# A change to a kernel

A Trainium2 kernel in raw Bass. Each change is traced through the code before it is run; then its result is given, and at the end why.

## The inputs

From the reference program:

~~~python
kernel_name = 'mk_flamingo_gated_d4_seqx_r8_6d53f1'
~~~

The reference program's inputs, by name, type and shape:

~~~text
x: float32 [16, 256, 128]
ctx_1024: float32 [16, 64, 128]
mask_Bx1xSxS2_ik1: int32 [16, 1, 256, 64]
g_xattn: float32 [4]
g_ffn: float32 [4]
L0_xattn_WQ: float32 [16, 128, 64]
L0_xattn_WK: float32 [16, 128, 64]
L0_xattn_WV: float32 [16, 128, 64]
L0_xattn_WO: float32 [1024, 128]
L0_ffn_weight: float32 [128, 128]
L0_ffn_bias: float32 [128]
L0_ffn_delta_w: float32 [128, 4]
L0_ffn_delta_act: float32 [1]
L1_xattn_Wv: float32 [8, 8]
L1_xattn_Wk: float32 [8, 8]
L1_xattn_Wq: float32 [8, 8]
L1_ffn_proj: float32 [128, 16]
L1_ffn_C1: float32 [16, 64]
L1_ffn_Win1: float32 [129, 64]
L1_ffn_Wout1: float32 [512, 64]
L1_ffn_C2: float32 [16, 64]
L1_ffn_Win2: float32 [513, 64]
L1_ffn_Wout2: float32 [128, 64]
L2_xattn_w_sim: float32 [384]
L2_xattn_b_sim: float32 [1]
L2_xattn_W_qv: float32 [512, 128]
L2_xattn_b_qv: float32 [128]
L2_ffn_input_ids: int32 [2, 64]
L2_ffn_gate_w: float32 [16, 128]
L2_ffn_gate_b: float32 [16]
L2_ffn_w13: float32 [16, 128, 128]
L2_ffn_w2: float32 [16, 128, 64]
L2_ffn_w13_s: float32 [128, 128]
L2_ffn_w2_s: float32 [128, 64]
L3_xattn_Wq: float32 [128, 128]
L3_xattn_bq: float32 [128]
L3_xattn_Wk: float32 [128, 128]
L3_xattn_bk: float32 [128]
L3_xattn_Wv: float32 [128, 128]
L3_xattn_bv: float32 [128]
L3_xattn_Wp: float32 [128, 128]
L3_xattn_bp: float32 [128]
L3_ffn_Wg: float32 [128, 8]
L3_ffn_W_in: float32 [8, 128, 512]
L3_ffn_W_out: float32 [8, 256, 128]
~~~

## The kernel

This version passes the check below. Parts that the changes do not touch are left out, as marked.

~~~python
import concourse.bass as bass
from concourse import mybir
from contextlib import ExitStack
class Steps:
    def __init__(self, eng, sem):
        self.eng, self.sem, self.n, self.base = eng, sem, 0, 0
    def __call__(self, ins):
        ins.then_inc(self.sem, 1)
        self.n += 1
        self.eng.wait_ge(self.sem, self.base + self.n)
    def loop(self, start, end, per, body):
        before = self.n
# ... lines 13 to 17 left out
def flamingo_stack(nc, A, out):
# ... lines 19 to 22 left out
    B, S, D, T = 16, 256, 128, 64
# ... lines 24 to 38 left out
    with ctx:
# ... lines 40 to 47 left out
        stats = sb("stats", [128, NT, 6])
# ... lines 49 to 90 left out
        psum = ctx.enter_context(nc.psum_tensor("bank", [128, 8 * 512], f32))
        bank = [psum[:, 512 * i:512 * (i + 1)] for i in range(8)]
# ... lines 93 to 111 left out
        class Narrow:
            def __init__(self):
                self.xn, self.xT, self.xT_evac = sem("n_xn"), sem("n_xT"), sem("n_xT_evac")
                self.nat, self.free, self.split = sem("n_nat"), sem("n_free"), sem("n_split")
# ... lines 116 to 151 left out
        k3 = type("L3Routing", (), {name: sem(f"k_{name}") for name in (
            "root", "marked", "ranks", "slots", "softmax", "scaled", "numbered", "normed", "added")})
# ... lines 154 to 220 left out
        NB3 = len(ROUTED3)
        TOTALS = slice(TOP3 * NE3 * ROUTED3[-1][1], TOP3 * NE3 * ROUTED3[-1][1] + NE3)
        SECONDS = [sum(16 * n for _, n in ROUTED3[i % 2:i + 1:2]) for i in range(NB3)]
# ... lines 224 to 360 left out
        def _(pe):
# ... lines 362 to 409 left out
            def attention0(s, G):
                def to_features(b):
                    pe.wait_ge(s.xn, b + 1)
                    if b:
                        pe.wait_ge(s.xT_evac, b)
                    if b == 3:
                        pe.wait_ge(kernel0_evac, 9)
                    if b > 6:
                        pe.wait_ge(q_xT_evac, b - 6)
                    for j in range(2):
                        mm = nc.tensor.transpose(bank[6][:, j * 128:(j + 1) * 128], xn[:, 0, j], ident[:, :])
                    mm.then_inc(s.xT, 1)
# ... lines 422 to 445 left out
                def values(b):
                    for r in (1, 0):
                        if b and r == 0:
                            pe.wait_ge(s.o_read, 2 * b)
                        for par in range(2):
                            mm = nc.tensor.matmul(bank[4 + r][64 * par:64 * par + 64, :], ctxT[:, b * T:(b + 1) * T],
                                                  wvo[:, par, 4 * r:4 * r + 4], start=True, stop=True)
                        mm.then_inc(s.v, 1)
# ... lines 454 to 469 left out
                to_features(0)
# ... lines 471 to 478 left out
                to_features(1)
# ... lines 480 to 490 left out
                for b in range(B):
                    values(b)
# ... lines 493 to 507 left out
                    if b + 2 < B:
                        to_features(b + 2)
# ... lines 510 to 524 left out
            def narrow_attention(L, s, G, down2=None):
# ... lines 526 to 528 left out
                def to_features(b):
                    pe.wait_ge(s.xn, t0 + b + 1)
                    if b and not wide:
                        pe.wait_ge(s.xT_evac, t0 + b)
                    if b and wide:
                        pe.wait_ge(s.q_evac, b)
                    if b > 3 and wide:
                        pe.wait_ge(s.p_read, b - 3)
                    if b == 2 and wide:
                        pe.wait_ge(e.o_read, NG)
                    dst = bank[7 if wide and b < 2 else 6]
                    for j in range(2):
                        mm = nc.tensor.transpose(dst[:, j * 128:(j + 1) * 128], xn[:, b % 2, j], ident[:, :])
                    if b >= B - AHEAD and not wide:
                        mm = nc.tensor.transpose(dst[:, 3 * 128:4 * 128], ahead[b % 4], ident[:, :])
                    mm.then_inc(s.xT, 1)
# ... lines 545 to 583 left out
                def maxima_transposes(b):
                    pe.wait_ge(s.split, t0 + b + 1)
# ... lines 586 to 603 left out
                def values(b):
                    if wide:
                        pe.wait_ge(s.free, 2 * t0 + 2 * b + 2)
                    elif b:
                        pe.wait_ge(s.exp, 2 * b - 1)
                    for j in range(2 if wide else 0):
                        nc.tensor.matmul(bank[5][:, 128 + j * NE3:128 + (j + 1) * NE3], xnT[:, b % 2, j * 128:(j + 1) * 128],
                                         wg3, start=True, stop=True)
                    for a in range(2):
                        mm = nc.tensor.matmul(bank[5 if wide else 0][64 * a:64 * a + 64, 0:128], ctxT[:, b * T:(b + 1) * T], wblk[:, 2],
                                              start=True, stop=True)
                    mm.then_inc(s.v, 1)
# ... lines 616 to 647 left out
                    pairs = TOP3 * NE3
                    view = dst[:, 0:pairs * n].rearrange("p (k e t) -> p k e t", k=TOP3, e=NE3)
                    nc.tensor.matmul(view, tri[:, :], marks, start=True, stop=False, skip_group_check=True)
                    for t in range(n - 1):
                        nc.tensor.matmul(view[:, :, :, t + 1:n], onesb[:, :],
                                         marks[:, :, :, t:t + 1].broadcast_to([128, TOP3, NE3, n - 1 - t]),
                                         start=False, stop=i == 0 and t == n - 2, skip_group_check=True)
                    if i:
                        nc.tensor.matmul(dst[:, 0:pairs * n].rearrange("p (c t) -> p c t", t=n), onesb[:, :],
                                         counts[:, (i - 1) % 2].unsqueeze(2).broadcast_to([128, pairs, n]),
                                         start=False, stop=True, skip_group_check=True)
                    nc.tensor.matmul(dst[:, pairs * n:pairs * n + NE3], onesb[:, :], counts[:, i % 2, 0:NE3], start=True, stop=True,
                                     skip_group_check=True).then_inc(k3.ranks, 1)
                def projected(b):
                    pe.wait_ge(s.yT_evac, b + 1)
                    if b:
                        ranks(b - 1, bank[6][:, 400:440])
                    projection(b)
                def last_projections():
                    pe.wait_ge(s.yT_evac, B - 1)
                    pe.wait_ge(s.p_read, B - 2)
                    projection(B - 2)
                    output_tokens(B - 1)
                    ranks(NB3 - 3, bank[3][:, 0:40])
                    output_features(B - 1)
                    pe.wait_ge(s.yT_evac, B)
                    projection(B - 1)
                    ranks(NB3 - 2, bank[2][:, 0:40])
                    ranks(NB3 - 1, bank[1][:, 0:40])
                def layer1():
                    to_features(1)
                    values(0)
                    natural(0, 1)
                    turned(0)
                    for b in range(B):
                        maxima_transposes(b)
                        if b + 1 < B:
                            natural(b + 1, 0)
                        shift(b)
                        if b:
                            output_tokens(b - 1)
                        if b + 2 < B:
                            to_features(b + 2)
                        if b + 1 < B:
                            values(b + 1)
                            natural(b + 1, 1)
                        if b == B - 1:
                            pe.wait_ge(s.free, 2 * B)
                            warm_array(6, 4)
                        weighted(b)
                        if b + 1 < B:
                            turned(b + 1)
                    warm_array(2, 4)
                    output_tokens(B - 1)
                def layer3():
                    last = NC2 * NG - LAG
                    to_features(0)
                    down2(last)
                    queries(0)
                    down2(last + 1)
                    pe.wait_ge(e.used, NC2 * NG)
                    natural(0, 0)
                    to_features(1)
                    down2(last + 2)
                    natural(0, 1)
                    queries(1)
                    turned(0)
                    down2(last + 3)
                    maxima_transposes(0)
                    values(0)
                    shift(0)
                    for b in range(B):
                        if b:
# ... lines 721 to 731 stand in the diff
                            queries(b + 2)
                        if b + 1 < B:
                            turned(b + 1)
                        if b and b < B - 1:
                            output_features(b - 1)
                        if b + 1 < B:
                            values(b + 1)
                            maxima_transposes(b + 1)
                        if b and b < B - 1:
                            projected(b - 1)
                        if b + 1 < B:
                            shift(b + 1)
                    last_projections()
                if wide:
                    layer3()
                else:
                    layer1()
            def similarity_row():
                pe.wait_ge(dma_w[0], len(early) * 16)
                pe.wait_ge(m.g2, 1)
                for n in range(2):
                    nc.tensor.matmul(bank[3 + n][0:96, :], w2x.rearrange("p k e -> p (k e)"), ctxT[:, n * 512:(n + 1) * 512],
                                     start=True, stop=True).then_inc(m.rb, 1)
            def similarity_values(n):
                dst = bank[5 + n]
                for k in range(4):
                    g = 4 * n + k
                    nc.tensor.matmul(dst[:, k * 128:(k + 1) * 128], ctxT[:, 2 * g * T:2 * (g + 1) * T], wqv[:, 1],
                                     start=k == 0, stop=False)
                nc.tensor.matmul(dst.rearrange("p (a k d) -> p a k d", a=1, k=4), ones[:, :],
                                 rows[:, ROW_QV:ROW_QV + 1, :].unsqueeze(2).broadcast_to([1, 1, 4, D]),
                                 start=False, stop=True).then_inc(m.u, 1)
            def quantised_ffn():
                half_transposes(HALVED - 1, 1)
                similarity_row()
                half_products(HALVED - 1, 1)
                similarity_values(0)
                similarity_values(1)
                def attention_features():
                    pe.wait_ge(narrow.xn, 1)
                    for j in range(2):
                        mm = nc.tensor.transpose(bank[6][:, j * 128:(j + 1) * 128], xn[:, 0, j], ident[:, :])
                    mm.then_inc(narrow.xT, 1)
                def attention_scores():
                    pe.wait_ge(narrow.xT_evac, 1)
                    pe.wait_ge(g_built, B)
                    pe.wait_ge(masked, 8)
                    halves = [slice(64 * k, 64 * k + 64) for k in range(2)]
                    for k in range(2):
                        nc.tensor.matmul(bank[4 + k], xnT[halves[k], 1, 0:128], g1[halves[k], 0, :], start=True, stop=False)
                    for k in range(2):
                        mm = nc.tensor.matmul(bank[4 + k], notmask[halves[k], 0, 0:128], negI[halves[k], :],
                                              start=False, stop=True)
                    mm.then_inc(narrow.nat, 1)
                def transposes(g):
                    pe.wait_ge(q_done, 2 * g + 2)
                    for j in range(TPG):
                        mm = nc.tensor.transpose(bank[0][:, j * 128:(j + 1) * 128], xn[:, 1, j], ident[:, :])
                    mm.then_inc(q_xT, 1)
                def products(g):
                    pe.wait_ge(q_xT_evac, turned_to(g))
                    if g > HALVED:
                        pe.wait_ge(q_o_read, turned_to(g) - 1)
                    for j in range(TPG):
                        mm = nc.tensor.matmul(bank[1][:, j * 128:(j + 1) * 128], xnT[:, 0, j * 128:(j + 1) * 128], wq0T[:, :],
                                              start=True, stop=True)
                    mm.then_inc(q_o, 1)
                transposes(NG - 2)
                pe.wait_ge(m.u_evac, 2)
                attention_features()
                products(NG - 2)
                attention_scores()
# ... lines 804 to 1164 left out
        def _(act):
# ... lines 1166 to 1210 left out
            def attention0(s):
# ... lines 1212 to 1221 left out
                def feature_evac(b):
                    act.wait_ge(s.xT, b + 1)
                    nc.scalar.copy(xnT[:, 0, 0:S], bank[6][:, 0:S]).then_inc(s.xT_evac, 1)
# ... lines 1225 to 1245 left out
                feature_evac(0)
# ... lines 1247 to 1253 left out
                feature_evac(1)
                for n in range(H + 5, H + 7):
                    layer0_key(n)
                maxima_evac(0)
                for n in range(H + 7, H + 9):
                    layer0_key(n)
                exponentials(0)
                for n in range(H + 9, 2 * H):
                    layer0_key(n)
                for n in range(4):
                    layer1_key(n)
                for b in range(B):
                    if b:
                        exponentials(b)
                    for n, r in enumerate((1, 0)):
                        act.wait_ge(s.v, 2 * b + n + 1)
                        nc.scalar.copy(vals[:, 4 * r:4 * r + 4], bank[4 + r][:, :].rearrange("p (c d) -> p c d", c=4)) \
                            .then_inc(s.v_evac, 1)
                    if b + 2 < B:
                        norms(b + 2)
                    if b == 1:
                        weights_evac()
                    if b > 2 and b % 2:
                        ffn_norms((b - 3) // 2)
                    if b > 7 and b % 2 == 0:
                        masks((b - 8) // 2)
                    if b > 4:
                        half_evac(*divmod(b - 5, 2))
                    turned_evac(b, 0)
                    turned_evac(b, 1)
                    if b + 2 < B:
                        feature_evac(b + 2)
                    turned_evac(b, 2)
                    if b + 1 < B:
                        maxima_evac(b + 1)
                    turned_evac(b, 3)
            def narrow_attention(L, s, scale):
                wide, t0 = L == 3, 0 if L == 1 else B
                def feature_evac(b):
                    act.wait_ge(s.xT, t0 + b + 1)
                    cp = nc.scalar.copy(xnT[:, (b if wide else b + 1) % 2, 0:S], bank[7 if wide and b < 2 else 6][:, 0:S])
                    if b >= B - AHEAD and not wide:
                        t = b - (B - AHEAD)
                        cp = nc.scalar.copy(xnT_all[:, t * 128:(t + 1) * 128], bank[6][:, 3 * 128:4 * 128])
                    cp.then_inc(s.xT_evac, 1)
                def query_evac(b):
                    act.wait_ge(s.q, b + 1)
                    nc.scalar.activation(qT[:, b % 2], bank[7][:, S:2 * S] if b < 2 else bank[6][:, 0:S], ACT.Identity,
                                         bias=colb[:, COL_BQ:COL_BQ + 1]).then_inc(s.q_evac, 1)
                def maxima_evac(b):
                    act.wait_ge(s.nmT, t0 + b + 1)
                    nmT = bank[4][:, 0:128] if wide else bank[6][:, S:S + 128]
                    cp = nc.scalar.copy(msplitT[:, :], nmT.bitcast(bf16))
                    if not wide and b + 1 >= B - AHEAD and b + 1 < B:
                        cp = nc.scalar.copy(lg[:, b + 1 - (B - AHEAD), 0:E1], bank[6][:, 3 * 128:3 * 128 + E1])
                    cp.then_inc(s.nmT_evac, 1)
                def exponentials(b):
                    act.wait_ge(s.shifted, t0 + b + 1)
                    for half in range(2):
                        nc.scalar.activation(pT[:, 2 * half:2 * half + 2].rearrange("p i c s -> p (i c s)"),
                                             psum[:, 1024 * half:1024 * (half + 1)], ACT.Exp, scale=scale).then_inc(s.exp, 1)
                def output_evac(b):
                    act.wait_ge(s.o, t0 + b + 1)
                    nc.scalar.copy(oF.rearrange("p c s -> p (c s)"), bank[7]).then_inc(s.o_evac, 1)
                def turned_evac(b):
                    act.wait_ge(s.yT, b + 1)
                    nc.scalar.copy(xnT[:, 1, S:2 * S], bank[TURNED_AT[b]][:, S:2 * S]).then_inc(s.yT_evac, 1)
                for b in range(2):
                    if b or wide:
                        feature_evac(b)
                    if b == 0:
                        nc.scalar.activation(warm[:, 1:2], ones[0:1, 0:1], ACT.Exp)
                    if wide:
                        query_evac(b)
                maxima_evac(0)
                if wide:
# ... lines 1330 to 1341 stand in the diff
                    if b + 1 < B:
                        maxima_evac(b + 1)
                if wide:
                    turned_evac(B - 1)
                    act.wait_ge(k3.softmax, 1)
                    nc.scalar.activation(pr, pr, ACT.Exp).then_inc(k3.softmax, 1)
            def similarity_row():
                for n in range(2):
                    act.wait_ge(m.rb, n + 1)
                    nc.scalar.activation(rb[:, n * 512:(n + 1) * 512], bank[3 + n][0:96, :], ACT.Identity,
                                         bias=colb[0:96, COL_BSIM:COL_BSIM + 1]).then_inc(m.rb_evac, 1)
            def similarity_values(n):
                act.wait_ge(m.u, n + 1)
                nc.scalar.copy(u2[:, 4 * n:4 * n + 4], bank[5 + n][:, :].rearrange("p (g d) -> p g d", g=4)) \
                    .then_inc(m.u_evac, 1)
            def quantised_ffn():
                half_evac(HALVED - 1, 1)
                similarity_row()
                similarity_values(0)
                similarity_values(1)
                ffn_norms(NG - 1)
                act.wait_ge(q_xT, turned_to(NG - 2))
                nc.scalar.copy(xnT[:, 0], bank[0][:, :]).then_inc(q_xT_evac, 1)
                act.wait_ge(narrow.xT, 1)
                nc.scalar.copy(xnT[:, 1, 0:S], bank[6][:, 0:S]).then_inc(narrow.xT_evac, 1)
                act.wait_ge(q_xT, turned_to(NG - 1))
                nc.scalar.copy(xnT[:, 0], bank[0][:, :]).then_inc(q_xT_evac, 1)
            def mumoe(first_similar):
                def norms(g):
                    act.wait_ge(front_sems.xT, max(g - FA - 1, 1))
                    for j in range(TPG):
                        t = TPG * g + j
                        ins = nc.scalar.activation(xn[:, g % 2, j], x[:, t], ACT.Identity, bias=lnt[:, 2, t:t + 1],
                                                   scale=rstd[:, t:t + 1])
                    ins.then_inc(front_sems.xn, 1)
                def gate_evac(g):
                    act.wait_ge(r_aT, g + 1)
                    nc.scalar.copy(aT, bank[0][0:48, :]).then_inc(r_aT_evac, 1)
                def rank_gates(g, k):
                    act.wait_ge(r_g, g + 1)
                    nc.scalar.copy((g1s, g2s)[k], bank[1 + k][:, :]).then_inc(r_g_evac, 1)
                def feature_evac(g):
                    act.wait_ge(front_sems.xT, g - FA + 1)
                    nc.scalar.copy(xnT_all[:, g * GW:(g + 1) * GW], bank[4 + g % 2 if g < NG - 1 else 7][:, :]) \
                        .then_inc(front_sems.xT_evac, 1)
                def logit_evac(g):
                    act.wait_ge(front_sems.lg, g - FA + 1)
                    nc.scalar.copy(lg[:, TPG * g:TPG * g + TPG, 0:E1], bank[6 + g % 2 if g < NG - 1 else 6][:, 0:TPG * E1]
                                   .rearrange("p (j e) -> p j e", j=TPG)).then_inc(front_sems.lg_evac, 1)
                def delta_roots(q):
                    tiles = slice(q * NT // 4, (q + 1) * NT // 4)
                    act.wait_ge(ent_delta, q + 1)
                    nc.scalar.activation(et2[:, tiles], et1[:, tiles], ACT.Sqrt).then_inc(ent_sqrt, 1)
                def turn(g, first=False, last=False):
                    for c in range(4):
                        act.wait_ge(r_h, 2 * g + c // 2 + 1)
                        nc.scalar.activation(hT[:, c], bank[4 + c % 2][:, :], ACT.Gelu).then_inc(r_h_evac, 1)
                        if c == 1:
                            if not first:
                                act.wait_ge(r_z2s, g)
                            else:
                                logit_evac(NG - 2)
                            rank_gates(g, 1)
                            if first:
                                feature_evac(NG - 1)
                            if not last:
                                gate_evac(g + 1)
                            else:
                                first_similar()
                    if first:
                        logit_evac(NG - 1)
                    if not last:
                        rank_gates(g + 1, 0)
                nc.scalar.activation(warm[:, 2:3], ones[0:1, 0:1], ACT.Sqrt)
                act.wait_ge(r_xn, 1)
                feature_evac(FA)
# ... lines 1418 to 1420 left out
                feature_evac(FA + 1)
                feature_evac(FA + 2)
# ... lines 1423 to 1426 left out
                feature_evac(FA + 3)
# ... lines 1428 to 1430 left out
                feature_evac(NG - 2)
# ... lines 1432 to 1567 left out
        def _(pool):
# ... lines 1569 to 1591 left out
            def attention_norms(n, s):
# ... lines 1593 to 1595 left out
                for b in range(1 if n == 1 else 0, B):
# ... lines 1597 to 1602 left out
                    if n == 1 and b in (B - AHEAD, B - AHEAD + TPG):
                        first = b - (B - AHEAD)
                        pool.wait_ge(s.split, first // 2 + 5)
# ... lines 1606 to 1784 left out
            def to_slots(i, first):
                if not first:
                    pool.wait_ge(k3.slots, i + 1)
# ... lines 1788 to 1813 left out
            pool.wait_ge(narrow.split, 15)
# ... lines 1815 to 1829 left out
            for n in range(2 * (B - 6), 2 * NB3):
# ... lines 1831 to 1833 left out
        def _(dve):
# ... lines 1835 to 1957 left out
            def attention0(s):
                def maxima(b):
                    for j in range(2):
                        dve.wait_ge(s.scores, 2 * b + j + 1)
                        ins = nc.vector.tensor_reduce(nmax[:, j], psum[:, 1024 * j:1024 * (j + 1)].rearrange(
                            "p (h t) -> p h t", t=T), AX.X, MAX, negate=True)
                    step(ins)
                def split(b):
                    both = nmax.rearrange("p j (h k) -> p (j h) k", k=8)
                    parts = msplit[:, 0].rearrange("p (n e) -> p n e", e=32)
                    step(nc.vector.tensor_copy(parts[:, :, 0:8], both))
                    tensor_tensor(parts[:, :, 8:16], both, parts[:, :, 0:8], SUB).then_inc(s.nmax, 1)
# ... lines 1970 to 1989 left out
                maxima(0)
                split(0)
                dve.wait_ge(tables_done, 1)
                quantised_weights()
                for b in range(B):
                    normalised(b, 0)
                    normalised(b, 1)
                    if b + 1 < B:
                        maxima(b + 1)
                        split(b + 1)
# ... lines 2000 to 2009 left out
            def narrow_attention(L, s, last_output):
# ... lines 2011 to 2013 left out
                def maxima(b, j):
                    dve.wait_ge(s.nat, 2 * t0 + 2 * b + j + 1)
                    nc.vector.tensor_reduce(nmax[:, j], psum[:, 2048:3072].rearrange("p (h t) -> p h t", t=T),
                                            AX.X, MAX, negate=True).then_inc(s.free, 1)
                def split(b):
                    dve.wait_ge(s.free, 2 * t0 + 2 * b + 2)
                    both = nmax.rearrange("p j (i h) -> p (j i) h", h=4)
                    parts = msplit.rearrange("p j (i e) -> p (j i) e", e=32)
                    step(nc.vector.tensor_copy(parts[:, :, 0:4], both))
                    tensor_tensor(parts[:, :, 4:8], both, parts[:, :, 0:4], SUB).then_inc(s.split, 1)
                def values(b):
                    dve.wait_ge(s.v, t0 + b + 1)
                    for j in range(2 if wide else 0):
                        t = 2 * b + j
                        stt(lg[:, t, 0:NE3], bank[5][:, 128 + j * NE3:128 + (j + 1) * NE3], spread3[:, t:t + 1], gate_bias, MUL, ADD)
                    v = bank[5 if wide else 0][:, 0:128].rearrange("p (k a d) -> p a k d", k=8, a=2)
                    for a in range(2):
                        rows_a = slice(64 * a, 64 * a + 64)
                        dst = vz[rows_a, b % 2, :, 9 * a:9 * a + HD]
                        if wide:
                            bias = vbias3[rows_a, :].rearrange("p (k a d) -> p a k d", k=8, a=2)
                            ins = tensor_tensor(dst, v[rows_a, a], bias[:, a], ADD)
                        else:
                            ins = nc.vector.tensor_copy(dst, v[rows_a, a])
                    ins.then_inc(s.v_evac, 1)
                def output(b):
                    dve.wait_ge(s.oT, t0 + b + 1)
                    o = bank[7].rearrange("p (k e) -> p k e", e=32)[:, :, 0:18].rearrange("p k (a e) -> p k a e", a=2)
                    sums = rsum.rearrange("p j h -> p (j h)")[:, 0:32].rearrange("p (k a) -> p k a", a=2)
                    step(nc.vector.reciprocal(sums, o[:, :, :, HD]))
                    tensor_tensor(y.rearrange("p j (k a d) -> p (j k) a d", a=2, d=HD), o[:, :, :, 0:HD],
                                  sums.unsqueeze(3).broadcast_to([128, 16, 2, HD]), MUL).then_inc(s.y, 1)
# ... lines 2046 to 2050 left out
                def projected(b):
                    dve.wait_ge(s.p, b + 1)
                    dve.wait_ge(biased, NG + b + 1)
                    dve.wait_ge(s.v_evac, t0 + b + 1)
                    tiles, both = slice(2 * b, 2 * b + 2), bank[PROJECTED_AT[b]][:, 0:2 * PX].rearrange("p (j c) -> p j c", j=2)
                    step(tensor_tensor(lg[:, tiles, 0:NE3], lg[:, tiles, 0:NE3], both[:, :, D:PX], ADD))
                    stt(x[:, tiles], both[:, :, 0:D], tg[:, 3:4], x[:, tiles], MUL, ADD).then_inc(s.p_read, 1)
                    dve.wait_ge(s.p_read, b + 1)
                    token_statistics(2 * b, 2)
                def moments(b):
                    for t in (2 * b, 2 * b + 1):
                        nc.vector.bn_aggr(xw[:, t, MEAN:VAR + 1], stats[:, t])
# ... lines 2063 to 2067 left out
                def choices(c):
                    for t in (2 * c, 2 * c + 1):
                        ins = nc.vector.max(mx83[:, t], lg[:, t, 0:NE3])
                    step(ins)
                    for t in (2 * c, 2 * c + 1):
                        ins = nc.vector.max_index(ix83[:, t], mx83[:, t], lg[:, t, 0:NE3])
                    step(ins)
                def mark(i):
                    start, n = ROUTED3[i]
                    tiles = slice(start, start + n)
                    per_expert = [128, TOP3, NE3, n]
                    step(nc.vector.tensor_copy(idx2[:, :, tiles], ix83[:, tiles, 0:TOP3].rearrange("p t k -> p k t")))
                    number = kconst[:, 2, 0:NE3].unsqueeze(1).unsqueeze(3).broadcast_to(per_expert)
                    step(tensor_tensor(onehot[:, :, :, tiles], idx2[:, :, tiles].unsqueeze(2).broadcast_to(per_expert),
                                       number, ALU.is_equal))
                    if i:
                        dve.wait_ge(k3.ranks, i)
                    marks = onehot[:, :, :, 0:start + n].rearrange("p k e t -> p (k e) t")
                    with nc.allow_low_precision(reason="counts up to NT are exact in bfloat16"):
                        nc.vector.tensor_reduce(counts[:, i % 2], marks, AX.X, ADD).then_inc(k3.marked, 1)
                def take_ranks(i, src):
                    dve.wait_ge(k3.ranks, i + 1)
                    width = TOP3 * NE3 * ROUTED3[i][1] + NE3
                    step(nc.vector.tensor_copy(rank[:, 0:width], src[:, 0:width]))
                def slots(i):
                    start, n = ROUTED3[i]
                    tiles, pairs = slice(start, start + n), TOP3 * NE3
                    wide = lambda v: v.unsqueeze(v.ndim).broadcast_to(list(v.shape) + [n])
                    r = rank[:, 0:pairs * n].rearrange("p (k e t) -> p k e t", k=TOP3, e=NE3)
                    held, at = kept[:, :, :, 0:n], place[:, :, :, 0:n]
                    tensor_tensor(at[:, 0], r[:, 0], wide(origin[:, 0]), ADD)
                    tensor_tensor(at[:, 1], wide(origin[:, 1]), r[:, 1], SUB)
                    step(tensor_scalar(room[:, 1], rank[:, pairs * n:pairs * n + NE3], -1.0, float(CAP3), MUL, ADD))
                    step(tensor_tensor(held, r, wide(room), ALU.is_lt))
                    step(tensor_tensor(held, held, onehot[:, :, :, tiles], MUL))
                    step(tensor_tensor(held, held, at, MUL))
                    step(nc.vector.tensor_reduce(packed[:, :, 0:n], held.rearrange("p k e t -> p k t e"), AX.X, ADD))
                    step(tensor_scalar(slots3[:, :, tiles], packed[:, :, 0:n], float(NOWHERE), None, ADD))
                    nc.vector.drain().then_inc(k3.slots, 1)
                def layer1():
                    middle, rest = slice(2 * TPG, SETTLED), slice(SETTLED, NT)
                    maxima(0, 0)
                    last_output(NG - 1)
                    nc.vector.drain().then_inc(layer_done, 1)
                    values(0)
                    maxima(0, 1)
                    for b in range(B):
                        split(b)
                        if b == 0:
                            moments_of(middle)
                        if b == 1:
                            first_root(middle)
                            for _ in range(3):
                                better_root(middle)
                            nc.vector.drain().then_inc(stats_ready, 1)
                        if b == 2:
                            dve.wait_ge(layer_done, 2)
                            moments_of(rest)
                            first_root(rest)
                        if b > 1:
                            added(b - 2)
                        if b == 3:
                            better_root(rest)
                        if b == 4:
                            better_root(rest)
                            better_root(rest)
                            nc.vector.drain().then_inc(stats_ready, 1)
                        if b + 1 < B:
                            maxima(b + 1, 0)
                        if b:
                            output(b - 1)
                        if b + 1 < B:
                            values(b + 1)
                            maxima(b + 1, 1)
                    added(B - 2)
                    output(B - 1)
                    added(B - 1)
                def layer3():
                    maxima(0, 0)
                    maxima(0, 1)
                    split(0)
# ... lines 2149 to 2159 stand in the diff
                            moments_of(rest)
                        if b == 2:
# ... lines 2162 to 2168 stand in the diff
                        if b == 0:
                            token_statistics(SETTLED, TPG)
                            nc.vector.drain().then_inc(layer_done, 1)
                        if b == 1:
                            first_root(rest)
                            better_root(rest)
                        if b == 2:
                            better_root(rest)
                            better_root(rest)
                            step(tensor_tensor(spread3[:, rest], lnt[:, 3, rest], rstd[:, rest], MUL))
                            nc.vector.drain().then_inc(stats_ready, 1)
                        if b > 2:
                            slots(b - 3)
                        values(b + 1)
# ... lines 2183 to 2201 stand in the diff
                    choices(B - 3)
                    moments(B - 3)
                    mark(NB3 - 3)
                    output(B - 1)
                    projected(B - 2)
                    take_ranks(NB3 - 3, bank[3][:, 0:40])
                    slots(NB3 - 3)
                    choices(B - 2)
# ... lines 2210 to 2220 stand in the diff
                    layer3()
                else:
                    layer1()
            def quantised_ffn():
                def output(g):
                    dve.wait_ge(biased, g + 1)
                    dve.wait_ge(q_o, turned_to(g))
                    residual(1, TPG * g, bank[1][:, :], q_o_read, turned_to(g), tiles=TPG)
                ends, last = None, slice(NT - 2 * TPG, NT)
                step(nc.vector.drain())
                moments_of(ends)
                first_root(ends)
                for _ in range(3):
                    better_root(ends)
                stt(lnt[:, 2, last], mean[:, last], -1.0, rstd[:, last], MUL, MUL).then_inc(att_sems.ready, 1)
                rounded(NG - 2)
                half_output(HALVED - 1, 1)
                block_scales(NG - 1)
                step(nc.vector.memset(vals[:, 0:4, :], 0.0))
                for a in range(2):
                    ins = nc.vector.memset(vz[64 * a:64 * a + 64, :, :, 9 * a + HD:9 * a + HD + 1], 1.0)
                step(ins)
                rounded(NG - 1)
                output(NG - 2)
                return output
            class Entmax:
                def __init__(self, q):
                    tiles = slice(q * NT // 4, (q + 1) * NT // 4)
                    self.count = q + 1
                    self.tiles = range(tiles.start, tiles.stop)
                    self.lg, self.zs, self.d, self.s1, self.s2, self.et1, self.et2, self.scan0, self.stats = (
                        v[:, tiles] for v in (lg, zs, dz, s1, s2, et1, et2, scan0, estats))
                    self.small = [small[:, n, tiles] for n in range(8)]
                    self.k, self.ik = (kconst[:, r].unsqueeze(1).broadcast_to([128, NT // 4, E1]) for r in range(2))
                def wide(self, v):
                    return v.unsqueeze(2).broadcast_to([128, NT // 4, E1])
                def variances(self):
                    if self.count == 1:
                        dve.wait_ge(narrow.nmT_evac, B - 1)
                    else:
                        dve.wait_ge(front_sems.lg_evac, 2 * self.count - FA)
                    for t in self.tiles:
                        ins = nc.vector.bn_stats(estats[:, t], lg[:, t])
                    step(ins)
                    (g, rg, _, _, _, dm, vs, _), (me, ve, mo, vo) = self.small, (self.stats[:, :, k] for k in (1, 2, 4, 5))
                    step(tensor_tensor(dm, me, mo, SUB))
                    step(tensor_tensor(vs, ve, vo, ADD))
                    step(tensor_tensor(dm, dm, dm, MUL))
                    step(stt(g, vs, 4.0 / E1, dm, MUL, ADD))
                    step(tensor_scalar(g, g, 4 * LN_EPS, None, ADD))
                    step(nc.vector.reciprocal(rg, g))
                def sorted(self):
                    for t in self.tiles:
                        ins = nc.vector.max(zs[:, t, 0:8], lg[:, t])
                    step(ins)
                    for t in self.tiles:
                        ins = nc.vector.match_replace(ztmp[:, t], zs[:, t, 0:8], lg[:, t], -3e38)
                    step(ins)
                    for t in self.tiles:
                        ins = nc.vector.max(zs[:, t, 8:16], ztmp[:, t])
                    step(ins)
                def deltas(self):
                    o, tt, flat = self, tensor_tensor, lambda v: v.rearrange("p t e -> p (t e)")
                    step(tt(o.d, o.zs, o.wide(o.zs[:, :, 0]), SUB))
                    step(tt(o.et1, o.d, o.d, MUL))
                    dve.wait_ge(pool_set, 2)
                    step(nc.vector.tensor_tensor_scan(flat(o.s1), flat(o.scan0), flat(o.d), 0.0, MUL, ADD))
                    step(nc.vector.tensor_tensor_scan(flat(o.s2), flat(o.scan0), flat(o.et1), 0.0, MUL, ADD))
                    step(tt(o.s1, o.s1, o.ik, MUL))
                    step(tt(o.s2, o.wide(o.small[0]), o.s2, SUB))
                    step(tt(o.s2, o.s2, o.ik, MUL))
                    step(tt(o.et1, o.s1, o.s1, MUL))
                    step(tt(o.et1, o.et1, o.s2, ADD))
# ... lines 2294 to 2304 left out
            def mumoe():
# ... lines 2306 to 2313 left out
                def output(g):
                    dve.wait_ge(r_o, g + 1)
                    residual(3, TPG * g, bank[7][:, :], r_o_read, g + 1, tiles=TPG)
# ... lines 2317 to 2333 left out
                output(0)
# ... lines 2335 to 2340 left out
                output(1)
                rank2(2)
                quarter[3].deltas()
                output(2)
# ... lines 2345 to 2347 left out
                for g in range(4, NG):
                    output(g - 1)
# ... lines 2350 to 2363 left out
                return output
            def similarity_attention(last_output):
# ... lines 2366 to 2400 left out
                def output(g):
                    dve.wait_ge(m.o, g + 1)
                    tiles = x[:, TPG * g:TPG * g + TPG].rearrange("p (k j) d -> p k j d", k=2)
                    o = psum[:, 2048:3072].rearrange("p (k j d) -> p k j d", k=2, d=D)[:, :, 0:2]
                    stt(tiles, o, tg[:, 2:3], tiles, MUL, ADD).then_inc(m.o_read, 1)
                    dve.wait_ge(m.o_read, g + 1)
# ... lines 2407 to 2410 left out
                for g in range(NG):
# ... lines 2412 to 2415 left out
                    if g:
                        output(g - 1)
# ... lines 2418 to 2448 left out
                return output
            def top8(values, mx8=mx8, ix8=ix8, ix8f=ix8f):
                for t in range(NT):
                    ins = nc.vector.max(mx8[:, t], values[:, t])
                step(ins)
                for t in range(NT):
                    ins = nc.vector.max_index(ix8[:, t], mx8[:, t], values[:, t])
                step(ins)
                step(nc.vector.tensor_copy(ix8f, ix8))
            def experts2(last_output):
# ... lines 2459 to 2498 left out
                def output(g):
                    dve.wait_ge(e.down, NC2 * (g + 1))
                    residual(5, TPG * g, bank[6][:, :], e.o_read, g + 1, tiles=TPG, statistics=False)
# ... lines 2502 to 2514 left out
                for n in range(LAG + 1, NC2 * NG):
# ... lines 2516 to 2518 left out
                    if g and c == LAG - 1:
                        output(g - 1)
# ... lines 2521 to 2545 left out
                return output
# ... lines 2547 to 2729 left out
~~~

## The check

Each version is built for the chip and then run in the instruction-level simulator with its race detector on. The run must end, and the outputs must be finite and agree with the reference within bounds. A version can fail by a data race, a semaphore race, a deadlock, NaN or inf, wrong values, a read of memory that it has not written, or a refusal by the build. The simulator fills memory that was never written with NaN and refuses most reads of bytes that still belong to an earlier tile.

## Change 1, to the kernel above

~~~diff
--- before.py
+++ after.py
@@ -721,11 +721,11 @@
                             output_tokens(b - 1)
                         if b + 1 < B:
                             natural(b + 1, 0)
-                        if b + 2 < B:
-                            to_features(b + 2)
                         if b == B - 1:
                             output_features(b - 1)
                         weighted(b)
+                        if b + 2 < B:
+                            to_features(b + 2)
                         if b + 1 < B:
                             natural(b + 1, 1)
                         if b + 2 < B:
@@ -1330,12 +1330,13 @@
                     act.wait_ge(e.down, NC2 * NG)
                 for b in range(B):
                     exponentials(b)
-                    if b + 2 < B:
+                    if b + 2 < B and not wide:
                         feature_evac(b + 2)
                     if wide and b == B - 1:
                         turned_evac(b - 1)
                     output_evac(b)
                     if wide and b + 2 < B:
+                        feature_evac(b + 2)
                         query_evac(b + 2)
                     if wide and b and b < B - 1:
                         turned_evac(b - 1)
@@ -2149,11 +2150,11 @@
                     last_output(NG - 1)
                     values(0)
                     rest = slice(SETTLED, NT)
-                    for b in range(B - 2):
+                    for b in range(B - 1):
                         if b:
                             output(b - 1)
                         if b > 1:
-                            moments(b - 2)
+                            projected(b - 2)
                         maxima(b + 1, 0)
                         if b == 1:
                             dve.wait_ge(layer_done, 7)
@@ -2162,7 +2163,7 @@
                             constants()
                         if b > 1:
                             choices(b - 2)
-                        if b > 1:
+                            moments(b - 2)
                             mark(b - 2)
                         maxima(b + 1, 1)
                         split(b + 1)
@@ -2183,19 +2184,6 @@
                         if b > 1:
                             dve.wait_ge(s.p, b)
                             take_ranks(b - 2, bank[6][:, 400:440])
-                        if b:
-                            projected(b - 1)
-                    output(B - 3)
-                    moments(B - 4)
-                    slots(NB3 - 5)
-                    maxima(B - 1, 0)
-                    choices(B - 4)
-                    mark(NB3 - 4)
-                    maxima(B - 1, 1)
-                    split(B - 1)
-                    values(B - 1)
-                    dve.wait_ge(s.p, B - 2)
-                    take_ranks(NB3 - 4, bank[6][:, 400:440])
                     output(B - 2)
                     projected(B - 3)
                     slots(NB3 - 4)
@@ -2210,11 +2198,11 @@
                     moments(B - 2)
                     mark(NB3 - 2)
                     projected(B - 1)
+                    take_ranks(NB3 - 2, bank[2][:, 0:40])
+                    slots(NB3 - 2)
                     choices(B - 1)
                     moments(B - 1)
                     mark(NB3 - 1)
-                    take_ranks(NB3 - 2, bank[2][:, 0:40])
-                    slots(NB3 - 2)
                     take_ranks(NB3 - 1, bank[1][:, 0:40])
                     slots(NB3 - 1)
                 if wide:
~~~

### Trace

1. Hunks in order.
- PE `layer3`: `to_features(b + 2)` moves from before `weighted(b)` to after it. It touches bank 6 columns 0:256 and the waits on `xn`, `q_evac`, `p_read` and `e.o_read`.
- ACT `narrow_attention`: for `wide`, `feature_evac(b + 2)` moves from after `exponentials(b)` to after `output_evac(b)`. It writes `xnT[:, b % 2, 0:S]`.
- DVE loop: `range(B - 2)` becomes `range(B - 1)`, and `projected(b - 2)` takes the place where `moments(b - 2)` stood.
- DVE: `moments(b - 2)` now sits between `choices` and `mark`.
- DVE: the trailing `projected(b - 1)` and the peeled trip are deleted.
- DVE tail: `take_ranks(NB3 - 2, bank[2])` and `slots(NB3 - 2)` move before `choices(B - 1)`.

2. Does every index still run once? B = 16. The old loop marked 0..11, then `mark(NB3 - 4)` beside `choices(B - 4)`, so NB3 = 16.
- The new loop has b = 0..14: `output` 0..13, `projected` 0..12, `choices`, `moments` and `mark` 0..12, `take_ranks` 0..12, `slots` 0..11, `maxima`, `split` and `values` 1..15.
- The tail begins with `output(14)`, `projected(13)`, `slots(12)`, `choices(13)`.
- The deleted wait `s.p, B - 2` is 14, and the loop's `dve.wait_ge(s.p, b)` at b = 14 supplies it. No index is lost or doubled.

3. Can PE and DVE block each other? In PE trip b, `to_features(b + 2)` waits for `s.p_read` >= b - 1 once b > 1, which means DVE `projected(b - 2)`.
- DVE now issues that in trip b, after `output(b - 1)`. `output` needs `oT` from `output_tokens(b - 1)`, the first item of PE trip b. `projected(b - 2)` needs `s.p` >= b - 1, from PE trip b - 1.
- Trip 2: PE does `output_tokens(1)`, `natural(3, 0)`, `weighted(2)`, then waits for p_read 1. DVE does `output(1)`, then `projected(0)` on `s.p` 1, given by PE trip 1.
- Trip 8: the wait is for p_read 7, supplied by `projected(6)`, whose input came in PE trip 7.
- Trip 13: the wait is for p_read 12, supplied by `projected(11)`. Trip 14 has no `to_features`.
No cycle here.

4. Does the rank exchange close a cycle? DVE trip b runs `mark(b - 2)`, then waits for `s.p` >= b. PE's `projected(b - 1)` in trip b runs `ranks(b - 2)`, then `projection(b - 1)`.
- At b = 14: `mark(12)` waits for ranks 12, met by `ranks(11)` in PE trip 13. `split(15)` and `values(15)` follow. PE reaches `ranks(12)` and `projection(13)`, and `s.p` becomes 14.
- `projected(13)` waits for yT_evac 14. ACT `turned_evac(13)` is in trip 14 and needs `output(13)`, done at the start of the DVE trip.
- `last_projections` waits for p_read 14, and tail `projected(13)` gives it after `output(14)`. That chain runs through.

5. ACT order: `exponentials(b)`, `output_evac(b)`, `feature_evac(b + 2)`, `query_evac(b + 2)`. PE order: `weighted(b)`, `to_features(b + 2)`, `natural(b + 1, 1)`, `queries(b + 2)`. The two sequences agree.
- At b = 15 neither does features, and `turned_evac(14)` still precedes `output_evac(15)`, matching `output_features(14)` before `weighted(15)`.
- Layer 1 keeps its place through `and not wide`.

6. Did `weighted(0)` rely on `to_features(2)` waiting for `q_evac` 2? Bank 7 holds the features and queries of blocks 0 and 1, and `output_evac` shows that `weighted` fills bank 7. The exponentials that produce `pT` follow `query_evac(1)` in ACT's program, and the Trainium skill's PSUM page gives that engine a strict FIFO queue. The body of `weighted` is left out, but its operand `pT` comes from those exponentials. The `e.o_read` wait still stands before the first bank 6 write.

7. Is a projection overwritten before DVE reads it, now that the read is later? `PROJECTED_AT` and `TURNED_AT` are left out, so bank 6 is taken as the tight case.
- After `projection(b - 2)` in trip b - 1, PE trip b does `output_tokens` and `weighted` in bank 7, and `natural` in psum 2048:3072, banks 4 and 5. The next bank 6 write is `to_features(b + 2)`, held by p_read b - 1.
- Trip 14 lacks that hold. `output_features(13)` may write columns 256:512 of a bank while `projected(12)` reads 0:2*PX. `output(13)` now precedes `projected(12)`, so a wait for `y` no longer orders them.
- `natural(15, 1)` comes earlier on PE and reuses the banks that `maxima(15, 0)` reads. `maxima(15, 0)` follows `projected(12)` on DVE, which itself waits for `p_read`. The wait inside `natural` is unseen. The printed `values` wait on `s.free` for both maxima of block 15 comes only after `output_features`. This leaves a modest residual doubt.
- `projection(13)` itself follows `ranks(12)`, which needs the counts of `mark(12)`, after `projected(12)`.

8. Do bank 6 ranks at 400:440 survive until read? `take_ranks(b - 2)` waits for `s.p` >= b. The next PE bank 6 write waits for `projected(b - 1)`, issued by DVE after that read. In trip 14 the read precedes `output(14)`, as in the deleted block, so `output_features(14)` stays behind it.

9. `xnT`: `feature_evac(b + 2)` overwrites parity b % 2, last read by PE `values(b)` in trip b - 1. It waits for xT b + 3, raised after that matmul. `turned_evac` uses columns S:2S, which are disjoint.

10. Is `moments(b - 2)` reading `stats` too soon after `token_statistics`? The skill's VectorE page warns that a same-engine read after write is not safe by itself. Between them are `maxima(b + 1, 0)` and `choices(b - 2)`, whose two `step` calls wait on later DVE instructions. The tail pair `choices(B - 3)`, `moments(B - 3)` has the same shape. `choices` reads `lg` after the `step` inside `projected`.

11. `rank`: `slots(b - 3)` reads it in trip b before `take_ranks(b - 2)` rewrites it. `counts[:, i % 2]` is protected by `dve.wait_ge(k3.ranks, i)`.
- In the tail, `take_ranks(14)` waits for ranks 15. PE needs `mark(14)` and `projection(15)`, both behind DVE `projected(15)`.
- `mark(15)` and then `ranks(15)` into bank 1 come afterwards. `slots(14)` reads its rank before `take_ranks(15)`.

12. `projected(0)` now falls in trip 2, after `moments_of(rest)` in trip 1. It is still before `constants()`, `choices(0)` and `moments(0)`, so `lg` and `stats` for tiles 0 and 1 are ready.

13. The indices match, the waits advance on all three engines, and buffer reuse keeps an order. The riskiest access is the later projection read in bank 6. `pe.wait_ge(s.p_read, b - 3)` closes it through trip 13, and trip 14 leans on the score-bank handshake. The forecast is a pass.

Verdict before the run: it passes the check (chance of passing: 82 in 100).

### Result

The version passed the check. It also gave the right result on a Trainium2 chip.

## Why change 1 passed

A near version failed with a data race:

~~~text
RaceCondition: Single-core race (core 0)
READ(stats) without proper synchronization with prior op WRITE(stats) which is DVE instruction #1554, but this READ is only synchronized with DVE instructions through #1553.
Prior Instruction I-11912 : DVE BNStats wait:S[n_p_read]>=2 out=[dt.float32@stats_set+12:[[192, 128], [1, 6]]] in=[dt.float32@xw_set+262:[[4192, 128], [1, 128]]] 
Current Instruction I-11916 : DVE BNStatsAggregate out=[dt.float32@xw_set+391:[[4192, 128], [1, 2]]] in=[dt.float32@stats_set+12:[[192, 128], [1, 6]]] 
~~~

From that version to this one:

~~~diff
--- before.py
+++ after.py
@@ -2163,6 +2163,6 @@
                             constants()
                         if b > 1:
+                            choices(b - 2)
                             moments(b - 2)
-                            choices(b - 2)
                             mark(b - 2)
                         maxima(b + 1, 1)
~~~

The easiest place to break is `stats`. `projected(b - 2)` ends in `token_statistics`, and `moments(b - 2)` later in the same trip reads the result with `nc.vector.bn_aggr`. Both run on DVE. A skill page warns that same-engine order alone does not make a read after write safe. A wait or an explicit drain must cover the write.

In this version `choices(b - 2)` stands between them. It ends twice in `step(ins)`, and `step` makes DVE wait for a later DVE instruction, on a queue the skill calls strict FIFO. That covers the BNStats writes. `maxima(b + 1, 0)` does not: it waits on `s.nat` and only increments `s.free`.

The near version put `moments(b - 2)` before `choices(b - 2)`. Its message names the pair: BNStats, DVE instruction #1554, writing `stats_set+12`, and I-11916 BNStatsAggregate reading it, synchronized only through #1553. That is the `step` order missing by one instruction. Offset 12 at six values per tile is tile 2, and the wait `n_p_read>=2` is `projected(1)`, so this is trip 3. Trip 2 was not reported; `constants()` stands there, likely with steps inside, though its body is left out.

The trace in hindsight. The forecast was right. Step 10 decided it: it names the two `step` calls of `choices` between the statistics and their read.

Step 11 is false where it says of `mark(14)` and `projection(15)`, "both behind DVE `projected(15)`". `mark(NB3 - 2)` is issued before `projected(B - 1)`, and DVE `projected(15)` waits for `s.p` 16, so `projection(15)` precedes it too. Taken literally the false order would be a deadlock.

Steps 6 and 7 leaned on left-out bodies and tables (`weighted`, `natural`, `PROJECTED_AT`, `TURNED_AT`). The pass shows no race reported over the trip 14 doubt in step 7; which unseen line orders it is not shown.

To carry over. To be kept: when statistics and their aggregation move closer together on DVE, find a wait on a DVE completion or an explicit drain between them; here `maxima(b + 1, 0)`, a reduction that waits on `s.nat` and only increments `s.free`, does not supply it.
